# A change to a kernel

A Trainium2 kernel in raw Bass. Each change is traced through the code before it is run; then its result is given, and at the end why.

## The inputs

From the reference program:

~~~python
kernel_name = 'mk_seq_postln_d1_jaxref_r4_a902ff'
_drawn_inputs = setup_inputs
def setup_inputs(seed: int=0):
    np.random.seed(seed)
    _w = jnp.asarray
    def _L0_attn_setup():
        import jax, jax.numpy as jnp
        import numpy as np
        DIM = 256
        N_HEADS = 16
        HEAD_DIM = DIM // N_HEADS
        SCALE = HEAD_DIM ** (-0.5)
        key = jax.random.key(seed)
        k1, k2, k3 = jax.random.split(key, 3)
        x = jax.random.normal(k1, (4, 512, DIM), dtype=jnp.float32)
        w_qkv = jax.random.normal(k2, (DIM, 3 * DIM), dtype=jnp.float32) * DIM ** (-0.5)
        w_proj = jax.random.normal(k3, (DIM, DIM), dtype=jnp.float32) * DIM ** (-0.5)
        b_proj = jnp.zeros((DIM,), dtype=jnp.float32)
        return {'x': x, 'w_qkv': w_qkv, 'w_proj': w_proj, 'b_proj': b_proj}
    _L0_attn_in = _L0_attn_setup()
    def _L0_ffn_setup():
        import jax, jax.numpy as jnp
        import numpy as np
        B, C, D = (2, 512, 256)
        I = 512
        E, K = (8, 2)
        CF = 1.25
        key = jax.random.key(seed)
        k1, k2, k3, k4 = jax.random.split(key, 4)
        scale = 0.02
        return {'hidden_states': jax.random.normal(k1, (B, C, D), jnp.float32), 'Wg': jax.random.normal(k2, (E, D), jnp.float32) * scale, 'W1': jax.random.normal(k3, (E, D, 2 * I), jnp.float32) * scale, 'W2': jax.random.normal(k4, (E, I, D), jnp.float32) * scale}
    _L0_ffn_in = _L0_ffn_setup()
    _d = {'L0_attn_x': _L0_attn_in['x'], 'L0_attn_w_qkv': _L0_attn_in['w_qkv'], 'L0_attn_w_proj': _L0_attn_in['w_proj'], 'L0_attn_b_proj': _L0_attn_in['b_proj'], 'L0_ffn_Wg': _L0_ffn_in['Wg'], 'L0_ffn_W1': _L0_ffn_in['W1'], 'L0_ffn_W2': _L0_ffn_in['W2']}
    _x0 = _d['L0_attn_x']
    _d['L0_attn_x'] = jax.random.normal(jax.random.fold_in(jax.random.key(seed), 1), (32, 512, 256), dtype=_x0.dtype)
    del _x0
    return _d
def setup_inputs(seed=0):
    import zlib
    import numpy as np
    out = dict(_drawn_inputs(seed))
    spreads = {'L0_attn_b_proj': (0.0, 0.1)}
    factors = {'L0_ffn_Wg': 3.652, 'L0_ffn_W1': 3.188, 'L0_ffn_W2': 3.181}
    for name, (base, spread) in spreads.items():
        noise = np.random.default_rng([zlib.crc32(name.encode()), seed]).standard_normal(out[name].shape)
        drawn = base * np.exp(spread * noise) if base else spread * noise
        out[name] = jnp.asarray(drawn.astype(out[name].dtype))
    for name, factor in factors.items():
        out[name] = (out[name] * factor).astype(out[name].dtype)
    return out
~~~

## The kernel

This version passes the check below. Parts that the changes do not touch are left out, as marked.

~~~python
from contextlib import ExitStack
import concourse.bass as bass
from concourse import mybir
P = 128
TILES = 4
SEQ = P * TILES
DIM = 256
KT = DIM // P
HEADS = 16
HD = DIM // HEADS
# ... lines 11 to 18 stand in the diff
ROWS = 3
EXPERTS = 8
TOPK = 2
FF = 512
FT = FF // P
SCALE = HD ** -0.5
EPS = 1e-5
ROW = DIM + 4
C_ID, C_DIFF, C_G1, C_E0 = DIM, DIM + 1, DIM + 2, DIM + 3
COL = 32
# ... lines 29 to 31 left out
BF16 = mybir.dt.bfloat16
U32 = mybir.dt.uint32
ALU = mybir.AluOpType
# ... lines 35 to 50 stand in the diff
def settle(engine, sem):
    engine.sem_inc(sem, 1)
def wait_emptied(engine, s_free, bank_and_value):
    bank, value = bank_and_value
    wait(engine, s_free[bank], value)
class Iteration:
    def __init__(self, pair, odd, n_seq, filling=False):
        self.filling = filling
        self.pair = pair
        self.b = 2 * pair + odd
        self.odd = odd % 2
        self.known = isinstance(pair, int)
        self.n_seq = n_seq
    def on(self, offset):
        return not self.known or 0 <= self.b + offset < self.n_seq
# ... lines 66 to 90 left out
def iterations(engine, n_seq, body, fills=2):
    for b in (-1, 0, 1):
        body(Iteration(b // 2, b % 2, n_seq, b >= 0))
    for first, end in ((1, fills // 2), (fills // 2, n_seq // 2 - 1)):
        if first < end:
            with engine.Fori(first, end) as pair:
                for odd in (0, 1):
                    body(Iteration(pair, odd, n_seq, end == fills // 2))
    for b in range(n_seq - 2, n_seq + 2):
        body(Iteration(b // 2, b % 2, n_seq))
QUARTERS, BLOCK = P // 32, 32
# ... lines 102 to 112 stand in the diff
        self.raw2 = raw[:, KT * 2 * FF:KT * 2 * FF + half].rearrange("p (k d) -> p k d", k=FT)
        self.w1_rows = w1.rearrange("e (a k i) f -> e a i k f", a=QUARTERS, i=BLOCK)
        self.w2_rows = w2.rearrange("e (k p) d -> e p k d", p=P)
    def load(self, engine, e, s_raw):
        for a in range(QUARTERS):
# ... lines 118 to 125 stand in the diff
    cap = table.shape[0] // EXPERTS
    per = cap // SEQ
    assert cap % SEQ == 0 and per % 2 == 0 and per <= n_seq - 2
# ... lines 129 to 131 left out
    with ExitStack() as ctx:
        def sb(name, shape, dt=F32):
            return ctx.enter_context(nc.sbuf_tensor(name, shape, dt))
        def psum(name, shape):
            return ctx.enter_context(nc.psum_tensor(name, shape, F32))
        def sem(name):
            return ctx.enter_context(nc.semaphore(name))
        ps_rows = [psum(f"ps_rows{i}", [P, SEQ]) for i in range(ROWS)]
        ps_cols = [psum(f"ps_cols{i}", [P, SEQ]) for i in range(2)]
        ps_pv = psum("ps_pv", [P, SEQ])
        ps_round = [psum(f"ps_round{i}", [P, SEQ]) for i in range(2)]
        ident = sb("ident", [P, P])
        before = sb("before", [P, P], BF16)
        ones = sb("ones", [P, P], BF16)
        half = sb("half", [P, TILES])
        number = sb("number", [P, EXPERTS])
        w_in = sb("w_in", [P, KT, 3 * DIM])
        w_qk_hi = sb("w_qk_hi", [P, KT, 4, P], F32R)
        w_qk_lo = sb("w_qk_lo", [P, KT, 4, P], F32R)
        w_v_hi = sb("w_v_hi", [P, KT, DIM], F32R)
        w_v_lo = sb("w_v_lo", [P, KT, DIM], F32R)
        w_out = sb("w_out", [P, KT, DIM])
# ... lines 154 to 160 stand in the diff
        x_t_hi = sb("x_t_hi", [P, KT, SEQ], F32R)
        x_t_lo = sb("x_t_lo", [P, KT, SEQ], F32R)
        qk_hi = [sb(f"qk_hi{i}", [P, 4, SEQ], F32R) for i in range(2)]
        qk_lo = [sb(f"qk_lo{i}", [P, 4, SEQ], F32R) for i in range(2)]
        v = [sb(f"v{i}", [P, TILES, HEADS, HD + 1]) for i in range(2)]
        q_stack, k_stack = stacks[:GROUPS], stacks[GROUPS:]
        peak = [sb(f"peak{i}", [P, UNITS]) for i in range(2)]
        peak_parts = [sb(f"peak_parts{i}", [P, 2 * UNITS], F32R) for i in range(2)]
        peak_rows = [sb(f"peak_rows{i}", [2 * UNITS, P]) for i in range(2)]
        pv = sb("pv", [P, SEQ])
        rsum = sb("rsum", [P, UNITS])
        o = sb("o", [P, TILES, DIM])
        o_t = sb("o_t", [P, KT, SEQ])
        y = sb("y", [P, TILES, DIM])
# ... lines 175 to 181 left out
        logit = sb("logit", [P, TILES, EXPERTS])
# ... lines 183 to 186 left out
        both = sb("both", [P, TILES, EXPERTS])
# ... lines 188 to 202 left out
        s_zero = sem("s_zero")
        s_pad = sem("s_pad")
        s_weights = sem("s_weights")
        s_wqk = sem("s_wqk")
        s_blank = sem("s_blank")
# ... lines 208 to 210 left out
        s_xb = sem("s_xb")
        s_stack = [sem(f"s_stack{g}") for g in range(GROUPS)]
        s_aug = [sem(f"s_aug{g}") for g in range(GROUPS)]
        s_rows = sem("s_rows")
        s_max = sem("s_max")
        s_phi = sem("s_phi")
# ... lines 217 to 240 left out
        block = ctx.enter_context(nc.Block())
        @block.sync
        def _(sp):
            sp.dma_start(xs[0][:].rearrange("p t c -> p (t c)"), x_rows[0]).then_inc(s_x[0], 16)
            sp.dma_start(w_in[:], w_qkv.rearrange("(k p) n -> p k n", p=P)).then_inc(s_weights, 16)
            sp.dma_start(w_out[:], w_proj.rearrange("(k p) n -> p k n", p=P)).then_inc(s_weights, 16)
# ... lines 247 to 253 stand in the diff
                    g, off = (s + 1) % 4, 0 if s < 3 else 1
                    if it.on(off):
                        wait(sp, s_cols, (b + (off - 1)) * 64 + (UNITS * (g + 1)))
# ... lines 257 to 275 stand in the diff
                        sp.dma_start(x1_rows[b - 2], row[it.odd][:, :, 0:DIM]).then_inc(s_y, 16)
                    if s == 3 and it.on(2) and not (it.known and b < 0):
                        wait(sp, s_xb, b + 1)
                        settle(sp, s_waited_sp)
                        if it.on(0):
                            sp.wait_ge(s_full, it.full("xT1", -1))
                            settle(sp, s_waited_sp)
                        sp.dma_start(xs[it.odd][:].rearrange("p t c -> p (t c)"), x_rows[b + 2]).then_inc(s_x[it.odd], 16)
                    if s == 3 and it.known and b == n_seq:
                        sp.wait_ge(s_pv, n_seq * UNITS)
                        weights.load(sp, 0, s_raw)
                    if it.filling:
                        if it.known:
                            sp.wait_ge(s_blank, 2)
# ... lines 290 to 296 left out
        def _(pool):
# ... lines 298 to 300 left out
            pool.memset(half[:], -0.5).then_inc(s_const, 1)
            pool.memset(blank[:], 0.0).then_inc(s_blank, 1)
# ... lines 303 to 309 left out
            pool.affine_select(out=before[:], in_=before[:], compare_op=ALU.is_gt, fill=0.0, base=0,
                               pattern=[[1, P]], channel_multiplier=-1).then_inc(s_const, 1)
# ... lines 312 to 327 stand in the diff
                for s in range(4):
                    if s == 3:
                        if it.on(-1):
# ... lines 331 to 334 left out
                            pool.tensor_tensor(rstd[:], var_eps[:], half[:], ALU.pow).then_inc(s_pool, 1)
                            pool.wait_ge(s_pool, 2 * b)
                            wait(pool, s_scatter, (b - 2) * (16 * TOPK * TILES))
                            wait(pool, s_y, (b - 2) * 16)
                            settle(pool, s_waited_pool)
                            for t in range(0 if it.known and b == n_seq else TILES):
                                pool.tensor_scalar(row[1 - it.odd][:, t, 0:DIM], y[:, t, :], mv[:, t, 0:1], rstd[:, t:t + 1],
                                                   ALU.subtract, ALU.mult).then_inc(s_x1, 1)
                        if it.on(1):
                            pool.wait_ge(s_x[1 - it.odd], it.pairs(1))
                            if it.on(-1):
                                wait_emptied(pool, s_free, it.emptied("proj1"))
# ... lines 347 to 362 left out
        def _(pe):
            pe.wait_ge(s_weights, 64)
            pe.wait_ge(s_const, 8)
            for k in range(KT):
                last = pe.transpose(ps_round[0][:, k * EXPERTS:(k + 1) * EXPERTS], gate_rows[:, k * P:(k + 1) * P],
                                    ident[0:EXPERTS, 0:EXPERTS])
            last.then_inc(s_gate, 1)
            pe.wait_ge(s_gate, 2)
            pe.wait_ge(s_wqk, 2)
            pe.wait_ge(s_zero, 2)
            def round_(it, name):
# ... lines 374 to 380 left out
                if kind == "peak":
                    pe.wait_ge(s_parts, (b + OFFSET[name]) * GROUPS + (n + 1))
# ... lines 383 to 401 left out
                elif kind == "turn":
                    pe.wait_ge(s_pvout, (b + OFFSET[name]) * GROUPS + (n + 1))
                    for t in range(TILES):
                        last = pe.transpose(ps_m[:, t * P:(t + 1) * P], pv[:, t * P:(t + 1) * P], ident[:])
                elif kind == "oT":
# ... lines 407 to 409 left out
                    for t in range(TILES):
                        last = pe.transpose(ps_m[:, t * P:(t + 1) * P], o[:, t, n * P:(n + 1) * P], ident[:])
                elif kind == "proj":
                    if n == 0:
                        result_of("oT1")
                    for t in range(2):
                        for k in range(KT):
                            tok = slice((2 * n + t) * P, (2 * n + t + 1) * P)
                            last = pe.matmul(ps_m[:, t * DIM:(t + 1) * DIM], o_t[:, k, tok], w_out[:, k, :],
                                             start=k == 0, stop=k == KT - 1)
                elif kind == "x1T":
                    pe.wait_ge(s_x1, (b - 1) * TILES)
                    for t in range(TILES):
                        last = pe.transpose(ps_m[:, t * P:(t + 1) * P], row[it.odd][:, t, n * P:(n + 1) * P], ident[:])
                elif kind == "logit":
                    result_of("x1T1")
                    for h in range(2):
                        for k in range(KT):
                            c = COL * (KT * h + k)
                            last = pe.matmul(ps_m[c:c + COL, 0:2 * P].rearrange("p (c q) -> p c q", c=2), gate_t[:, k, :],
                                             x1_t[:, k, :].rearrange("p (c h q) -> p h c q", c=2, h=2)[:, h],
                                             start=True, stop=True)
                elif kind == "logitT":
                    result_of("logit")
                    for c in range(2):
                        last = pe.transpose(ps_m[:, c * P:(c + 1) * P], logit_t[:, c * P:(c + 1) * P], ident[:])
                else:
                    pe.wait_ge(s_route, (b - 2) * ROUTE + COUNTED)
                    pe.matmul(ps_m[:, 0:EXPERTS], before[:], row_count[:], start=True, stop=False)
                    last = pe.matmul(ps_m[:, 0:EXPERTS], ones[:], carry[:], start=False, stop=True)
                last.then_inc(s_full, 1)
            def body(it):
                b = it.b
                for s in range(4):
# ... lines 444 to 463 stand in the diff
                            g, off = ((s + 2) % 4, -1 if s < 2 else 0) if t >= 0 else ((s + 1) % 4, -1 if s < 3 else 0)
                            t %= TILES
                            if it.on(off):
                                if t == 0:
                                    wait(pe, s_pvout, (b + off) * GROUPS + g)
                                pe.wait_ge(s_exp, (b + off) * 64 + (16 * g + HG * (t + 1)))
                                par = (it.odd + off) % 2
                                for h in range(HG):
# ... lines 472 to 480 stand in the diff
            def body(it):
                b = it.b
                def full(name):
                    act.wait_ge(s_full, it.full(name))
# ... lines 485 to 501 stand in the diff
                            act.copy(x_t_hi[:, n, :], ps_m[:]).then_inc(s_xhi, 1)
                        elif kind == "qk":
                            full(name)
                            act.copy(qk_hi[(it.odd + 1) % 2][:, n, :], ps_m[:]).then_inc(s_hi, 1)
                        elif kind == "v":
                            copy_out(name, v[(it.odd + 1) % 2][:, 2 * n:2 * n + 2, :, 0:HD],
                                     ps_m[:].rearrange("p (t h d) -> p t h d", t=2, h=HEADS))
                        elif kind == "oT":
                            copy_out(name, o_t[:, n, :], ps_m[:])
                        elif kind == "x1T":
                            copy_out(name, x1_t[:, n, :], ps_m[:])
                        elif kind == "logit":
                            copy_out(name, logit_t[:], ps_m[:, 0:2 * P])
                for s in range(4):
                    for j in range(UNITS):
                        if j == 2:
                            g, off = (s + 1) % 4, -1 if s < 3 else 0
                            if it.on(off):
                                act.wait_ge(s_pv, (b + off) * 16 + (4 * g + 4))
                                before_ = {0: ("turn0", -1), 1: ("turn1", 0), 2: ("turn2", 0), 3: ("turn3", 0)}[s]
# ... lines 522 to 529 stand in the diff
                                wait(act, s_pv, (b + off) * 16 + (4 * g + j // HG - 1))
# ... lines 531 to 538 stand in the diff
            iterations(act, n_seq, body)
            act.wait_ge(s_raw, LOADED)
            act.wait_ge(s_cols, n_seq * ALL)
            for raw_w, hi, _ in weights.pieces(0):
# ... lines 543 to 559 stand in the diff
            split_weights(lambda hi, lo, raw: dve.tensor_tensor(lo, raw, hi.bitcast(F32),
                                                                ALU.subtract)).then_inc(s_wqk, 1)
            dve.wait_ge(s_gate, 1)
            dve.wait_ge(s_zero, 1)
            dve.tensor_copy(gate_t[:, :, 0:EXPERTS],
                            ps_round[0][:, 0:KT * EXPERTS].rearrange("p (k e) -> p k e", k=KT)).then_inc(s_gate, 1)
            for i in range(2):
                dve.memset(v[i][:, :, :, HD:HD + 1], 1.0)
            dve.memset(ps_pv[:], 0.0)
            dve.memset(carry[:], 0.0)
            dve.memset(count[:, 0, :], 0.0).then_inc(s_zero, 1)
            def body(it):
# ... lines 572 to 574 left out
                def turn_sums(name, g):
                    full(name)
                    ps_m = ps_round[it.bank(name)]
                    parts = ps_m[:].rearrange("p (u d) -> p u d", d=32)
                    dve.reciprocal(rsum[:], parts[:, :, HD]).then_inc(s_rsum, 1)
                def turn(name, g):
                    beta = b + OFFSET[name]
                    ps_m = ps_round[it.bank(name)]
                    dve.wait_ge(s_rsum, beta * GROUPS + (g + 1))
# ... lines 584 to 588 left out
                def low_part(n):
                    par = (it.odd + 1) % 2
# ... lines 591 to 594 left out
                def low_x(n):
                    dve.wait_ge(s_xhi, (b + 1) * KT + (n + 1))
                    bank = it.bank(f"xT{n}")
                    dve.tensor_tensor(x_t_lo[:, n, :], ps_round[bank][:], x_t_hi[:, n, :].bitcast(F32),
                                      ALU.subtract).then_inc(s_free[bank], 1)
                def project(n):
# ... lines 601 to 604 left out
                    if n == 0:
                        wait(dve, s_x1, beta * TILES)
# ... lines 607 to 623 left out
                def route_top():
# ... lines 625 to 628 left out
                    wait_emptied(dve, s_free, it.emptied("logitT"))
# ... lines 630 to 656 left out
                def route_place():
# ... lines 658 to 662 left out
                def route_own():
                    wait_emptied(dve, s_free, it.emptied("place"))
# ... lines 665 to 675 left out
                def route_sum():
                    wait(dve, s_scatter, (b - 2) * (16 * TOPK * TILES))
# ... lines 678 to 680 left out
                def route_gates(n):
# ... lines 682 to 690 left out
                    else:
                        link(dve.tensor_tensor(row[it.odd][:, :, C_DIFF], g0[:], row[it.odd][:, :, C_G1], ALU.subtract))
                        dve.tensor_copy(row[it.odd][:, :, C_E0], chosen[:, 0, :])
# ... lines 694 to 704 stand in the diff
                for s in range(4):
                    for j in range(UNITS):
                        if (s, j) in route and it.on(-2):
                            route[s, j][0](*route[s, j][1:])
                        if it.on(0):
                            n = s * UNITS + j
# ... lines 711 to 737 stand in the diff
                    dve.wait_ge(s_pool, 2 * b)
                    dve.wait_ge(s_scatter, (b - 2) * (16 * TOPK * TILES))
                    dve.wait_ge(s_y, (b - 2) * 16)
                    for t in range(TILES):
                        dve.tensor_scalar(row[1 - it.odd][:, t, 0:DIM], y[:, t, :], mv[:, t, 0:1], rstd[:, t:t + 1],
                                          ALU.subtract, ALU.mult).then_inc(s_x1, 1)
            iterations(dve, n_seq, body)
            for i, (raw_w, hi, lo) in enumerate(weights.pieces(0)):
                dve.wait_ge(s_whi, i + 1)
                dve.tensor_tensor(lo, raw_w, hi.bitcast(F32), ALU.subtract).then_inc(s_wlo, 1)
def experts(nc, table, weights, x1_dram):
    cap = table.shape[0] // EXPERTS
    per = cap // SEQ
# ... lines 751 to 756 left out
    with ExitStack() as ctx:
        def sb(name, shape, dt=F32):
            return ctx.enter_context(nc.sbuf_tensor(name, shape, dt))
        def psum(name, shape):
            return ctx.enter_context(nc.psum_tensor(name, shape, F32))
        def sem(name):
            return ctx.enter_context(nc.semaphore(name))
        ps_hid = [psum(f"ps_hid{i}", [P, 2, SEQ]) for i in range(2)]
# ... lines 765 to 770 left out
        w1_hi, w1_lo, w2_hi, w2_lo = weights.w1_hi, weights.w1_lo, weights.w2_hi, weights.w2_lo
# ... lines 772 to 780 left out
        s_rows = [sem(f"s_rows{i}") for i in range(2)]
# ... lines 782 to 801 left out
            def __init__(self, e, par, lead, half, odd, last=False):
                self.e, self.par, self.lead, self.half, self.odd, self.last = e, par, lead, half, odd, last
                self.n = half * 2 + odd
                self.first = isinstance(half, int) and self.n == 0
                self.final_expert = isinstance(e, int) and e == EXPERTS - 1
# ... lines 807 to 826 left out
        def _(sp):
            def load_rows(odd, n):
                for a in range(QUARTERS):
                    sp.dma_start(quarters[odd][a * BLOCK:(a + 1) * BLOCK], chunk_x[n, a]).then_inc(s_rows[odd], 16)
                sp.dma_start(meta_rows[odd][:], chunk_meta[n]).then_inc(s_rows[odd], 16)
            load_rows(0, 0)
            load_rows(1, 1)
            def body(k):
                if k.lead and k.odd and not k.final_expert:
                    wait(sp, s_w, k.e * W_PIECES)
# ... lines 837 to 847 left out
        def _(pool):
            def add_out(buf, n):
                pool.wait_ge(s_scaled, n * TILES + TILES)
                wait(pool, s_add, n * ADDED)
# ... lines 852 to 856 left out
            def body(k):
                if not k.first:
                    add_out(1 - k.odd, k.n - 1)
                if k.lead and k.odd and not k.final_expert:
                    pool.wait_ge(s_raw, k.e * LOADED + LOADED)
                    wait(pool, s_out, k.e * per)
                    settle(pool, s_waited_pool)
                    for i, (raw, hi, lo) in enumerate(weights.pieces(1 - k.par)):
                        pool.tensor_copy(hi, raw).then_inc(s_whi, 1)
                        pool.wait_ge(s_whi, k.e * W_PIECES + (i + 1))
                        pool.tensor_tensor(lo, raw, hi.bitcast(F32), ALU.subtract).then_inc(s_w, 1)
# ... lines 868 to 870 left out
        def _(pe):
            def hidden(c, f):
                wait(pe, s_mul, c.n * FT + (f - 1))
                for part in range(2):
                    cols = slice(part * FF + f * P, part * FF + (f + 1) * P)
# ... lines 876 to 882 stand in the diff
            def output(par, buf, n):
                wait(pe, s_scaled, n * TILES)
                pe.wait_ge(s_hlo, n * FT + FT)
                for t in range(TILES):
                    i = 0
                    for f in range(FT):
                        for hh, w in ((h_hi, w2_hi), (h_hi, w2_lo), (h_lo, w2_hi)):
                            last = pe.matmul(ps_out[:, t, :], hh[buf][:, f, t * P:(t + 1) * P], w[par][:, f, :],
                                             start=i == 0, stop=i == 3 * FT - 1)
                            i += 1
                last.then_inc(s_out, 1)
            def body(k):
                if k.lead and not k.odd:
                    wait(pe, s_w, k.e * W_PIECES)
# ... lines 897 to 906 left out
        def _(act):
# ... lines 908 to 911 left out
            def gelu(c, f):
                act.wait_ge(s_hid, c.n * FT + (f + 1))
                act.activation(act_in[f % 2][:], ps_hid[f % 2][:, 0, :], ACT.Gelu).then_inc(s_gelu, 1)
            def high_h(c, f):
                if f == 0:
                    wait(act, s_out, c.n - 1)
                act.wait_ge(s_mul, c.n * FT + (f + 1))
                act.copy(h_hi[c.odd][:, f, :], hid[f % 2][:]).then_inc(s_hhi, 1)
            def scale(buf, n):
                act.wait_ge(s_out, n + 1)
                act.wait_ge(s_meta, n + 1)
                wait(act, s_add, n * ADDED - ADDED)
# ... lines 924 to 943 left out
        def _(dve):
            dve.memset(expert_no[:], -1.0).then_inc(s_eno, 1)
            def turn(buf, n, loads):
                dve.wait_ge(s_rows[buf], loads)
# ... lines 948 to 951 left out
            def low_x(buf, n):
                for k in range(KT):
                    dve.wait_ge(s_xhi, n * KT + (k + 1))
                    dve.tensor_tensor(x_lo[buf][:, k, :], turned[:, k, :], x_hi[buf][:, k, :].bitcast(F32),
                                      ALU.subtract).then_inc(s_xlo, 1)
# ... lines 957 to 994 left out
def final_norm(nc, y_dram, out_dram):
# ... lines 996 to 999 left out
    with ExitStack() as ctx:
        def sb(name, shape, dt=F32):
            return ctx.enter_context(nc.sbuf_tensor(name, shape, dt))
# ... lines 1003 to 1010 left out
        half = sb("fhalf", [P, TILES])
# ... lines 1012 to 1028 left out
        def _(sp):
            def body(i, r, q):
                wait(sp, s_norm, i * TILES - (RING_Y - 1) * TILES)
# ... lines 1032 to 1045 left out
        def _(pool):
            pool.memset(half[:], -0.5).then_inc(s_half, 1)
            pool.wait_ge(s_half, 1)
            def body(i, r, q):
                pool.wait_ge(s_bn, i * 8 + 8)
                wait(pool, s_norm, i * TILES - (RING_Y - 1) * TILES)
# ... lines 1052 to 1054 left out
                pool.tensor_tensor(rstd[r][:], var_eps[r][:], half[:], ALU.pow).then_inc(s_rstd, 1)
            rings(pool, body)
        @block.vector
        def _(dve):
            def statistics(i, r, q):
# ... lines 1060 to 1066 left out
            def normalise(i, r, q):
                dve.wait_ge(s_rstd, i + 1)
                wait(dve, s_store[r], q * 16)
# ... lines 1070 to 1072 left out
            def body(i, r, q):
                statistics(i, r, q)
# ... lines 1075 to 1083 left out
def transformer_layer(nc, x, w_qkv, w_proj, b_proj, w_gate, w1, w2, out):
    n_tokens = x.shape[0] * x.shape[1]
    cap = n_tokens * TOPK * 5 // 4 // EXPERTS
# ... lines 1087 to 1095 stand in the diff
_INS = ["L0_attn_x", "L0_attn_w_qkv", "L0_attn_w_proj", "L0_attn_b_proj", "L0_ffn_Wg", "L0_ffn_W1", "L0_ffn_W2"]
def kernel(**inputs):
    import concourse.bacc as _bacc
# ... lines 1099 to 1111 left out
~~~

## The check

Each version is built for the chip and then run in the instruction-level simulator with its race detector on. The run must end, and the outputs must be finite and agree with the reference within bounds. A version can fail by a data race, a semaphore race, a deadlock, NaN or inf, wrong values, a read of memory that it has not written, or a refusal by the build. The simulator fills memory that was never written with NaN and refuses most reads of bytes that still belong to an earlier tile. The race detector takes semaphore waits and drains, with what follows from them, as order. Queue order serves between TensorE's matmuls and transposes, except in the row-tile case below; on another engine it does not order a compute instruction's write after an earlier compute instruction's read, whatever the distance. It also counts as data races, when nothing orders them, two engines on one PSUM bank and 32-partition quadrant, reads included; two matmuls from different row tiles of one tiling mode into one bank and quadrant; and two Pool instructions in which different Q7 cores both read or both write the same 16 partitions, the cores being counted from each operand's start partition. A wait on an engine's compute instruction covers its earlier compute instructions. Most reads of SBUF or PSUM bytes last written under another tensor's name are refused, padding included.

## Change 1, to the kernel above

~~~diff
--- before.py
+++ after.py
@@ -11,8 +11,11 @@
 GROUPS = 4
 HG = HEADS // GROUPS
 GP = HG * HD
-STACK = 4 * HD
+TERMS = 3
+STACK = TERMS * HD
 AUG = 2
+HALF = P // 2
+PAIRS = HG // 2
 UNITS = HG * TILES
 ALL = GROUPS * UNITS
 RING = 8
@@ -35,16 +38,18 @@
 ACT = mybir.ActivationFunctionType
 AX = mybir.AxisListType
 ROUNDS = [
-    (0, 1, "x1T0", -2), (0, 3, "x1T1", -2), (0, 5, "peak3", -1), (0, 7, "turn1", -1), (0, 9, "xT0", 1),
-    (0, 11, "logit", -2), (0, 13, "xT1", 1), (0, 15, "logitT", -2),
-    (1, 3, "qk0", 1), (1, 5, "peak0", 0), (1, 7, "turn2", -1), (1, 11, "qk1", 1), (1, 15, "qk2", 1),
-    (2, 1, "place", -2), (2, 3, "qk3", 1), (2, 5, "peak1", 0), (2, 7, "turn3", -1), (2, 11, "oT0", -1), (2, 13, "oT1", -1),
-    (2, 15, "proj0", -1),
-    (3, 3, "proj1", -1), (3, 5, "peak2", 0), (3, 7, "turn0", 0), (3, 11, "v0", 1), (3, 15, "v1", 1),
+    (0, 1, "xT0", 1), (0, 1, "xT1", 1), (0, 5, "peak3", -1), (0, 5, "turn1", -1), (0, 9, "x1T0", -2),
+    (0, 9, "x1T1", -2), (0, 13, "logit", -2),
+    (1, 1, "logitT", -2), (1, 1, "qk0", 1), (1, 5, "peak0", 0), (1, 5, "turn2", -1), (1, 9, "qk1", 1), (1, 13, "qk2", 1),
+    (2, 1, "place", -2), (2, 1, "qk3", 1), (2, 5, "peak1", 0), (2, 5, "turn3", -1), (2, 9, "v0", 1), (2, 13, "oT0", -1),
+    (2, 13, "oT1", -1),
+    (3, 1, "proj0", -1), (3, 5, "peak2", 0), (3, 5, "turn0", 0), (3, 9, "proj1", -1), (3, 13, "v1", 1),
 ]
 NAMES = [r[2] for r in ROUNDS]
 OFFSET = {r[2]: r[3] for r in ROUNDS}
-AT = {(r[0], r[1]): r[2] for r in ROUNDS}
+AT = {(s, j): [r[2] for r in ROUNDS if r[:2] == (s, j)] for s in range(4) for j in range(UNITS)}
+def rows_unit(j):
+    return 1 - j % 2, j // (2 * TILES), j % (2 * TILES) // 2
 def wait(engine, sem, value):
     if not isinstance(value, int) or value > 0:
         engine.wait_ge(sem, value)
@@ -102,11 +107,11 @@
 LOADED = 16 * (QUARTERS + 1)
 W_PIECES = 3
 class Weights:
-    def __init__(self, stacks, probs, w1, w2):
+    def __init__(self, stacks, w2_buf, probs, w1, w2):
         flat = [stack[:].rearrange("p h n -> p (h n)") for stack in stacks]
         half = FT * DIM
-        self.w1_hi, self.w1_lo = [[flat[i + j].rearrange("p (k f) -> p k f", k=KT) for j in range(2)] for i in (0, 2)]
-        self.w2_hi, self.w2_lo = [[flat[4 + j][:, i * half:(i + 1) * half].rearrange("p (k d) -> p k d", k=FT)
+        self.w1_hi, self.w1_lo = [[flat[i + j:i + j + KT] for j in (0, 2 * KT)] for i in (0, KT)]
+        self.w2_hi, self.w2_lo = [[w2_buf[:, 2 * j + i].rearrange("p (k d) -> p k d", k=FT)
                                    for j in range(2)] for i in range(2)]
         raw = probs[:].rearrange("p r n -> p (r n)")
         self.raw1 = raw[:, 0:KT * 2 * FF].rearrange("p (k f) -> p k f", k=KT)
@@ -118,8 +123,8 @@
             engine.dma_start(self.raw1[a * BLOCK:(a + 1) * BLOCK], self.w1_rows[e, a]).then_inc(s_raw, 16)
         engine.dma_start(self.raw2, self.w2_rows[e]).then_inc(s_raw, 16)
     def pieces(self, par):
-        return [(self.raw1[:, 0], self.w1_hi[par][:, 0], self.w1_lo[par][:, 0]),
-                (self.raw1[:, 1], self.w1_hi[par][:, 1], self.w1_lo[par][:, 1]),
+        return [(self.raw1[:, 0], self.w1_hi[par][0], self.w1_lo[par][0]),
+                (self.raw1[:, 1], self.w1_hi[par][1], self.w1_lo[par][1]),
                 (self.raw2, self.w2_hi[par], self.w2_lo[par])]
 def attention(nc, x, w_qkv, w_proj, b_proj, w_gate, x1_dram, table, stacks, probs, weights):
     n_seq = x.shape[0]
@@ -154,7 +159,6 @@
         bias = sb("bias", [P, DIM])
         gate_rows = sb("gate_rows", [EXPERTS, DIM])
         gate_t = sb("gate_t", [P, KT, COL])
-        zero_rows = sb("zero_rows", [2 * UNITS, P])
         blank = sb("blank", [P, TILES, ROW])
         xs = [sb(f"xs{i}", [P, TILES, DIM]) for i in range(2)]
         xb = [sb(f"xb{i}", [P, TILES, DIM]) for i in range(2)]
@@ -247,7 +251,6 @@
             sp.dma_start(gate_rows[:], w_gate).then_inc(s_weights, 16)
             sp.dma_start(bias[:], b_proj.rearrange("(a n) -> a n", a=1).to_broadcast([P, DIM])).then_inc(s_weights, 16)
             sp.dma_start(xs[1][:].rearrange("p t c -> p (t c)"), x_rows[1]).then_inc(s_x[1], 16)
-            sp.wait_ge(s_zero, 1)
             def body(it):
                 b = it.b
                 for s in range(4):
@@ -257,19 +260,23 @@
                         settle(sp, s_waited_sp)
                         wait_emptied(sp, s_free, it.emptied("qk3", off - 1))
                         if it.known and b + off == 0:
-                            sp.wait_ge(s_pad, 3 * g + 3)
+                            sp.wait_ge(s_pad, 2 * g + 2)
                         par = (it.odd + off) % 2
-                        m, part = g // 2, slice(GP * (g % 2), GP * (g % 2) + GP)
+                        m, first = g // 2, GP * (g % 2)
                         hi, lo = qk_hi[par], qk_lo[par]
-                        for r, (a, c) in enumerate([(hi, hi), (lo, hi), (hi, lo), (lo, lo)]):
-                            rows = slice(HD * r, HD * r + HD)
-                            sp.dma_start(q_stack[g][rows].bitcast(F32), a[part, m, :].bitcast(F32)).then_inc(s_stack[g], 16)
-                            sp.dma_start(k_stack[g][rows].bitcast(F32), c[part, 2 + m, :].bitcast(F32)).then_inc(s_stack[g], 16)
-                        sp.dma_start(q_stack[g][STACK:STACK + AUG].bitcast(F32), zero_rows[:]).then_inc(s_stack[g], 16)
+                        for half_ in range(2):
+                            part = slice(first + half_ * (GP // 2), first + (half_ + 1) * (GP // 2))
+                            for r, (a, c) in enumerate([(hi, hi), (lo, hi), (hi, lo)]):
+                                rows = slice(HALF * half_ + HD * r, HALF * half_ + HD * (r + 1))
+                                sp.dma_start(q_stack[g][rows].bitcast(F32), a[part, m, :].bitcast(F32)).then_inc(s_stack[g], 16)
+                                sp.dma_start(k_stack[g][rows].bitcast(F32), c[part, 2 + m, :].bitcast(F32)).then_inc(s_stack[g], 16)
                     g, off = (s - 1) % 4, 0 if s > 0 else -1
                     if it.on(off):
                         wait_emptied(sp, s_free, it.emptied(f"peak{g}"))
-                        sp.dma_start(q_stack[g][STACK:STACK + AUG].bitcast(F32), peak_rows[g % 2][:]).then_inc(s_aug[g], 16)
+                        for half_ in range(2):
+                            rows = slice(HALF * half_ + STACK, HALF * half_ + STACK + AUG)
+                            sp.dma_start(q_stack[g][rows].bitcast(F32),
+                                         peak_rows[g % 2][half_ * UNITS:(half_ + 1) * UNITS]).then_inc(s_aug[g], 16)
                     if s == 0 and it.on(-2):
                         wait(sp, s_x1, (b - 1) * TILES)
                         settle(sp, s_waited_sp)
@@ -312,16 +319,14 @@
             pool.wait_ge(s_blank, 1)
             pool.memset(blank[:].bitcast(U32)[:, :, C_ID:C_ID + 1], FAR).then_inc(s_blank, 1)
             for g in range(GROUPS):
-                if g == 0:
-                    pool.wait_ge(s_blank, 2)
-                else:
-                    pool.wait_ge(s_pad, 3 * g)
-                pool.memset(k_stack[g][STACK:].bitcast(F32), 0.0).then_inc(s_pad, 1)
-                pool.wait_ge(s_pad, 3 * g + 1)
-                pool.memset(k_stack[g][STACK:STACK + AUG].bitcast(F32), 1.0).then_inc(s_pad, 1)
-                pool.wait_ge(s_pad, 3 * g + 2)
-                pool.memset(q_stack[g][STACK:].bitcast(F32), 0.0).then_inc(s_pad, 1)
-            pool.wait_ge(s_pad, 3 * GROUPS)
+                for half_ in range(2):
+                    rows = slice(HALF * half_ + 32, HALF * half_ + HALF)
+                    if g + half_ == 0:
+                        pool.wait_ge(s_blank, 2)
+                    else:
+                        pool.wait_ge(s_pad, 2 * g + half_)
+                    pool.memset(k_stack[g][rows].bitcast(F32), 1.0).then_inc(s_pad, 1)
+            pool.wait_ge(s_pad, 2 * GROUPS)
             pool.wait_ge(s_weights, 64)
             def body(it):
                 b = it.b
@@ -444,20 +449,22 @@
                     for j in range(UNITS):
                         if it.on(0):
                             if j == 0:
-                                pe.wait_ge(s_stack[s], (b + 1) * (16 * 9))
+                                pe.wait_ge(s_stack[s], (b + 1) * (16 * 4 * TERMS))
                             n = s * UNITS + j
                             last_use = n - ROWS if n >= ROWS else (ALL - 1 - (ALL - 1 - n) % ROWS) - ALL
                             wait(pe, s_max, b * ALL + (last_use + 1))
-                            t, h = j % TILES, j // TILES
-                            pe.matmul(ps_rows[n % ROWS][:], q_stack[s][:, h, t * P:(t + 1) * P],
-                                      k_stack[s][:, h, :], start=True, stop=True).then_inc(s_rows, 1)
+                            half_, h, t = rows_unit(j)
+                            part = slice(HALF * half_, HALF * half_ + STACK)
+                            pe.matmul(ps_rows[n % ROWS][:], q_stack[s][part, h, t * P:(t + 1) * P],
+                                      k_stack[s][part, h, :], start=True, stop=True).then_inc(s_rows, 1)
                         g, off = (s + 2) % 4, -1 if s < 2 else 0
                         if it.on(off):
                             if j == 0:
-                                pe.wait_ge(s_aug[g], (b + (off + 1)) * 16)
+                                pe.wait_ge(s_aug[g], (b + (off + 1)) * 32)
                             wait(pe, s_exp, (b + off) * 64 + (16 * g + j - 1))
-                            t, h = j // HG, j % HG
-                            pe.matmul(ps_cols[j % 2][:], k_stack[g][:, h, t * P:(t + 1) * P], q_stack[g][:, h, :],
+                            t, h, half_ = j // HG, j % HG // 2, j % 2
+                            part = slice(HALF * half_, HALF * half_ + STACK + AUG)
+                            pe.matmul(ps_cols[j % 2][:], k_stack[g][part, h, t * P:(t + 1) * P], q_stack[g][part, h, :],
                                       start=True, stop=True).then_inc(s_cols, 1)
                         if j % HG == 1:
                             t = j // HG - 1
@@ -472,9 +479,9 @@
                                     last = pe.matmul(ps_pv[32 * h:32 * h + HD + 1, :], v[par][:, t, HG * g + h, :],
                                                      probs[:, (HG * t + h) % RING, :], start=t == 0, stop=t == TILES - 1)
                                 last.then_inc(s_pv, 1)
-                        name = AT.get((s, j))
-                        if name and it.on(OFFSET[name]):
-                            round_(it, name)
+                        for name in AT[s, j]:
+                            if it.on(OFFSET[name]):
+                                round_(it, name)
             iterations(pe, n_seq, body)
         @block.scalar
         def _(act):
@@ -485,17 +492,16 @@
                 def copy_out(name, out, in_):
                     full(name)
                     act.copy(out, in_).then_inc(s_free[it.bank(name)], 1)
-                def empty(s, j):
-                    name = AT.get((s, j))
-                    if name and it.on(OFFSET[name]):
+                def empty(name):
+                    if it.on(OFFSET[name]):
                         ps_m = ps_round[it.bank(name)]
                         kind, n = name.rstrip("0123"), int(name[-1]) if name[-1].isdigit() else 0
                         if kind == "peak":
                             beta = b + OFFSET[name]
                             if n >= 2:
-                                act.wait_ge(s_aug[n - 2], (beta + 1) * 16)
+                                act.wait_ge(s_aug[n - 2], (beta + 1) * 32)
                             else:
-                                wait(act, s_aug[n + 2], beta * 16)
+                                wait(act, s_aug[n + 2], beta * 32)
                             copy_out(name, peak_rows[n % 2][:], ps_m[0:2 * UNITS, 0:P])
                         elif kind == "xT":
                             full(name)
@@ -522,8 +528,8 @@
                                 if not it.known or (it.b + off) * 4 + g > 0:
                                     act.wait_ge(s_full, it.full(*before_))
                                 act.copy(pv[:], ps_pv[:]).then_inc(s_pvout, 1)
-                        if j:
-                            empty(s, j - 1)
+                        for name in AT[s, j - 1] if j else []:
+                            empty(name)
                         g, off = (s + 2) % 4, -1 if s < 2 else 0
                         if it.on(off):
                             if j % HG == 0:
@@ -531,8 +537,6 @@
                             act.wait_ge(s_cols, (b + off) * 64 + (16 * g + j + 1))
                             act.activation(probs[:, j % RING, :], ps_cols[j % 2][:], ACT.Exp,
                                            scale=SCALE).then_inc(s_exp, 1)
-                        if j == UNITS - 1:
-                            empty(s, j)
                         if s == 2 and j == 2 and it.on(-2):
                             act.wait_ge(s_route, (b - 2) * ROUTE + LED)
                             act.activation(e_lead[:], lead[:], ACT.Exp).then_inc(s_lead, 1)
@@ -543,17 +547,17 @@
                 act.copy(hi, raw_w).then_inc(s_whi, 1)
         @block.vector
         def _(dve):
-            dve.memset(gate_t[:], 0.0)
-            dve.memset(zero_rows[:], 0.0).then_inc(s_zero, 1)
+            dve.memset(gate_t[:], 0.0).then_inc(s_zero, 1)
             dve.wait_ge(s_weights, 64)
             def split_weights(part):
                 for m in range(4):
                     for g in range(2):
                         for k in range(KT):
-                            raw = w_in[:, k, m * P + g * GP:m * P + (g + 1) * GP].rearrange("p (h r) -> p r h", h=HG)
+                            raw = w_in[:, k, m * P + g * GP:m * P + (g + 1) * GP].rearrange("p (h a r) -> p a r h",
+                                                                                            h=PAIRS, a=2)
                             cols = slice(g * GP, (g + 1) * GP)
-                            part(*[w[:, k, m, cols].rearrange("p (r h) -> p r h", h=HG) for w in (w_qk_hi, w_qk_lo)],
-                                 raw)
+                            part(*[w[:, k, m, cols].rearrange("p (a r h) -> p a r h", a=2, h=PAIRS)
+                                   for w in (w_qk_hi, w_qk_lo)], raw)
                 return part(w_v_hi[:], w_v_lo[:], w_in[:, :, 2 * DIM:])
             split_weights(lambda hi, lo, raw: dve.tensor_copy(hi, raw)).then_inc(s_wqk, 1)
             dve.wait_ge(s_wqk, 1)
@@ -694,11 +698,11 @@
                         link(dve.tensor_copy(row[it.odd][:].bitcast(U32)[:, :, C_ID], token[:]))
                         linked()
                         dve.tensor_scalar(token[:], token[:], float(SEQ), None, ALU.add).then_inc(s_slot, 1)
-                norm = {(3, 0): (project, 0), (3, 3): (statistics, 0), (3, 4): (aggregates, 0),
-                        (3, 5): (project, 1), (3, 6): (statistics, 1), (3, 7): (aggregates, 1)}
-                route = {(1, 3): (route_top,), (1, 4): (route_experts,), (1, 6): (route_chosen,), (1, 7): (route_hot,),
-                         (1, 10): (route_both,), (1, 11): (route_count, 1), (1, 12): (route_count, 2),
-                         (1, 14): (route_count, 3), (1, 15): (route_total,), (2, 3): (route_place,),
+                norm = {(3, 3): (project, 0), (3, 4): (statistics, 0), (3, 5): (aggregates, 0),
+                        (3, 11): (project, 1), (3, 12): (statistics, 1), (3, 13): (aggregates, 1)}
+                route = {(1, 2): (route_top,), (1, 4): (route_experts,), (1, 5): (route_chosen,), (1, 6): (route_hot,),
+                         (1, 8): (route_both,), (1, 9): (route_count, 1), (1, 10): (route_count, 2),
+                         (1, 12): (route_count, 3), (1, 13): (route_total,), (2, 3): (route_place,),
                          (2, 4): (route_own,), (2, 6): (route_pos,), (2, 7): (route_slots,), (2, 10): (route_sum,),
                          (2, 11): (route_gates, 0), (2, 12): (route_gates, 1), (2, 14): (route_gates, 2),
                          (2, 15): (route_gates, 3)}
@@ -711,27 +715,30 @@
                             dve.wait_ge(s_rows, b * ALL + (n + 1))
                             if j == 0:
                                 wait(dve, s_parts, b * GROUPS + (s - 1))
-                            dve.tensor_reduce(peak[s % 2][:, j:j + 1], ps_rows[n % ROWS][:], AX.X, ALU.max,
+                            half_, h, t = rows_unit(j)
+                            u = (half_ * PAIRS + h) * TILES + t
+                            dve.tensor_reduce(peak[s % 2][:, u:u + 1], ps_rows[n % ROWS][:], AX.X, ALU.max,
                                               negate=True).then_inc(s_max, 1)
                         g, off = (s - 1) % 4, 0 if s > 0 else -1
                         if j in (1, 2) and it.on(off):
-                            parts = peak_parts[g % 2]
+                            parts = peak_parts[g % 2][:].rearrange("p (a r u) -> p a r u", a=2, r=AUG)
+                            heads = peak[g % 2][:].rearrange("p (a u) -> p a u", a=2)
                             if j == 1:
                                 if not it.known or (b + off, g) >= (0, 2):
                                     dve.wait_ge(s_full, it.full(f"peak{(g - 2) % 4}", -1 if g in (0, 3) else 0))
                                 dve.wait_ge(s_max, b * ALL + s * UNITS)
-                                dve.tensor_copy(parts[:, 0:UNITS], peak[g % 2][:]).then_inc(s_phi, 1)
+                                dve.tensor_copy(parts[:, :, 0], heads).then_inc(s_phi, 1)
                             else:
                                 dve.wait_ge(s_phi, b * GROUPS + s)
-                                dve.tensor_tensor(parts[:, UNITS:], peak[g % 2][:], parts[:, 0:UNITS].bitcast(F32),
+                                dve.tensor_tensor(parts[:, :, 1], heads, parts[:, :, 0].bitcast(F32),
                                                   ALU.subtract).then_inc(s_parts, 1)
-                        if j in (8, 9) and it.on(-1 if s < 3 else 0):
-                            (turn_sums if j == 8 else turn)(f"turn{(s + 1) % 4}", (s + 1) % 4)
-                        low = {(1, 5): 0, (1, 13): 1, (2, 0): 2, (2, 5): 3}
+                        if j in (6, 7) and it.on(-1 if s < 3 else 0):
+                            (turn_sums if j == 6 else turn)(f"turn{(s + 1) % 4}", (s + 1) % 4)
+                        low = {(1, 3): 0, (1, 11): 1, (1, 15): 2, (2, 3): 3}
                         if it.on(1) and (s, j) in low:
                             low_part(low[s, j])
-                        if it.on(1) and s == 0 and j in (11, 15):
-                            low_x((j - 11) // 4)
+                        if it.on(1) and s == 0 and j in (3, 4):
+                            low_x(j - 3)
                         if (s, j) in norm and it.on(-1):
                             norm[s, j][0](norm[s, j][1])
                 if it.known and b == n_seq:
@@ -876,7 +883,7 @@
                     i = 0
                     for k in range(KT):
                         for w, xx in ((w1_hi, x_hi), (w1_lo, x_hi), (w1_hi, x_lo)):
-                            last = pe.matmul(ps_hid[f % 2][:, part, :], w[c.par][:, k, cols], xx[c.odd][:, k, :],
+                            last = pe.matmul(ps_hid[f % 2][:, part, :], w[c.par][k][:, cols], xx[c.odd][:, k, :],
                                              start=i == 0, stop=i == 3 * KT - 1)
                             i += 1
                 last.then_inc(s_hid, 1)
@@ -1087,9 +1094,10 @@
     x1 = nc.dram_tensor("x1", [n_tokens, DIM], F32).ap()
     table = nc.dram_tensor("expert_rows", [EXPERTS * cap, ROW], F32).ap()
     with ExitStack() as ctx:
-        stacks = [ctx.enter_context(nc.sbuf_tensor(f"stack{i}", [P, HG, SEQ], F32R)) for i in range(2 * GROUPS)]
+        stacks = [ctx.enter_context(nc.sbuf_tensor(f"stack{i}", [P, PAIRS, SEQ], F32R)) for i in range(2 * GROUPS)]
+        w2_buf = ctx.enter_context(nc.sbuf_tensor("w2_buf", [P, 4, FT * DIM], F32R))
         probs = ctx.enter_context(nc.sbuf_tensor("probs", [P, RING, SEQ], F32))
-        weights = Weights(stacks, probs, w1, w2)
+        weights = Weights(stacks, w2_buf, probs, w1, w2)
         attention(nc, x, w_qkv, w_proj, b_proj, w_gate, x1, table, stacks, probs, weights)
         experts(nc, table, weights, x1)
     final_norm(nc, x1, out.rearrange("b s c -> (b s) c"))
~~~

### Trace

1. The hunks, in order.
 - Constants: STACK goes from 64 to 48 (TERMS=3). HALF=64 and PAIRS=2 are new.
 - ROUNDS has new slots at j=1,5,9,13, some with two rounds. AT becomes lists. `rows_unit` is new.
 - Weights: w1 goes to lists of flat stacks, w2 to `w2_buf`. `pieces` follows.
 - `zero_rows` and SP's `s_zero` wait go.
 - SP stack loads: 12 DMAs per group. Aug loads: 2 DMAs per group.
 - Pool: 8 memsets of `k_stack`, and `s_pad` totals 8.
 - PE: row-half matmuls into `ps_rows` and `ps_cols`, a loop over rounds, waits of 192 and 32.
 - ACT: `empty(name)`, `s_aug` scaled by 32, and the empty at j=15 goes.
 - DVE: weight permutation, norm/route/turn/low slots, `peak` columns, layout of `peak_parts`.
 - Experts: w1 indexed `[par][k]`. Allocation: stacks [P,2,512], `w2_buf` [P,4,1024].

2. Does the head permutation hold? The raw columns are read as `"p (h a r) -> p a r h"`, so the head in a group is 2h+a. They land at column 32a+2r+h. SP takes partitions `first + half_*32` and 32 onward into 16 rows by 2 pairs, so source 2r+h becomes row r, pair h. Both sides hold 32*512 = 16*2*512 elements. The cols matmul uses `h, half_ = j % HG // 2, j % 2`, which is head 2h+half = j%4. The pv matmul reads `probs[:, (HG * t + h) % RING` with v head HG*g+h, the same head. Closed. The raw view has three free dimensions, and the Trainium skill's VectorE operand page gives tensor_tensor three 3-D patterns. Its SBUF page describes an operand's later dims as steps along the partition, with dim 0 separate, so three free steps fit.

3. Are the products complete? q rows are hi, lo, hi and k rows are hi, hi, lo: hi·hi + lo·hi + hi·lo. The dropped lo·lo is second order in the F32R rounding, far below what bounds would notice. Rows and cols matmuls use the same terms, and the peak cancels in the softmax ratio anyway.

4. Peaks. `rows_unit(j)`: j=0 gives (1,0,0), j=1 (0,0,0), j=7 (0,0,3), j=8 (1,1,0), j=15 (0,1,3). All 16 units appear once. Column u=(half*2+h)*4+t. `peak_parts` as (a r u) gives transposed rows 16a+8r+4h+t. The aug DMA takes rows 16*half to 16*half+15 into 2 rows of 1024: row r, pair h, token 128t+p. 16*128 = 2*2*512. Matches.

5. Unwritten bytes? The rows matmul reads rows 0-47 and 64-111, all written by the 12 DMAs. The cols matmul reads to 49 and 113. k rows 48,49 come from the memset over 32-63 (and 96-127) of 1.0, and its rows 32-47 are overwritten by the r=2 DMA after `sp.wait_ge(s_pad, 2 * g + 2)`. q rows 48,49 come from the aug DMA. Zeros are no longer needed, since the rows matmul stops at row 48. Each memset starts at 32 or 96 and spans 32 partitions. Closed.

6. Counts. Stack: 2 halves * 3 * 2 = 12 DMAs = 192 = `16 * 4 * TERMS`. Aug: 2*16 = 32, in PE and in ACT alike. Could the next iteration's DMAs raise these early? SP first waits `s_cols` for the previous use of that group, and PE passed its own wait before those cols. `s_pad`: increments 1..8, waits 2g+half, end 8. `s_zero`: `gate_t` memset gives 1, `count` memset gives 2; PE waits 2. SP no longer reads `zero_rows`. Closed.

7. Does the aug DMA race with the last cols reading rows 48,49? SP issued the stack load of the same group one step earlier behind `wait(sp, s_cols, ...)`, and SP runs in order, so every such read is finished.

8. Row tiles are the new hazard. `ps_rows[n % 3]`: uses n and n-3 have opposite halves, so different row tiles hit one bank, and the Trainium skill's PSUM page reports a collision unless software orders them. PE first waits `s_max >= b*64 + last_use + 1`; for n=3 this is DVE's reduce of n=0, itself behind `s_rows`. At the wrap, n=0 gives last_use=-1 (n=63, bank 0), n=1 gives -3 (n=61, bank 1), n=2 gives -2 (n=62, bank 2). All ordered. `ps_cols[j % 2]` takes half j%2, so each bank keeps one row tile, and `s_exp` orders reuse as well. Bases 0 and 64 with 48 or 50 rows fit 64-row tiles. Closed by the `s_max` wait.

9. Can the new round order deadlock? There are 25 rounds before and after. A middle trip, each bank's previous round and who empties it:
 - xT0 (0,1) after proj1, DVE (3,11). xT1 after v1, ACT (3,14). peak3 (0,5) after xT0, DVE (0,3). turn1 after xT1, DVE (0,4). x1T0 (0,9) after peak3, ACT (0,6). x1T1 after turn1, DVE (0,7). logit (0,13) after x1T0, ACT (0,10).
 - logitT (1,1) after x1T1. qk0 after logit, ACT (0,14). peak0 (1,5) after logitT, DVE (1,2). turn2 after qk0, DVE (1,3). qk1 (1,9) after peak0. qk2 (1,13) after turn2, DVE (1,7).
 - place (2,1) after qk1, DVE (1,11). qk3 after qk2, DVE (1,15), which needs PE only up to (1,15). peak1 after place, DVE (2,3). turn3 after qk3, DVE (2,3). v0 (2,9) after peak1. oT0 (2,13) after turn3. oT1 after v0, ACT (2,10).
 - proj0 (3,1) after oT0, ACT (2,14). peak2 after oT1. turn0 after proj0, DVE (3,3). proj1 (3,9) after peak2. v1 (3,13) after turn0, DVE (3,7).
 Every emptying lies in an earlier slot. Edge trips b=-1, 0, 1, n_seq-1, n_seq, n_seq+1 follow likewise: at n_seq, oT0 follows place, DVE (2,3), and oT1 follows turn3. The bodies of `bank`, `full` and `emptied` are left out.

10. Data inputs of moved rounds. place needs COUNTED; route_total is at (1,13), before (2,1). oT0 needs o from turn3, DVE (2,7). The copy of v0 into `v[(it.odd + 1) % 2]` overwrites what sequence b-1 reads; its last pv matmul is at PE (2,1), and ACT waits for v0's `s_full` at (2,9), later on PE, whose matmuls complete in order. xT overwrites `x_t_hi` after v1 the same way. x1T0 at (0,9) keeps its `s_x1` wait.

11. Did DVE lose an ordering wait? project 0, statistics 0, aggregates 0 now stand in adjacent slots, the spacing project 1 had already. route_hot to route_both still has turn's `s_rsum` wait between. The `rsum` rewrite follows the `s_max` self-wait at j=1. The lines inside the route functions are partly left out; their call order is unchanged.

12. Experts. Parity 0 uses flat 0-1 (hi) and 2-3 (lo), parity 1 uses 4-5 and 6-7. `w2_buf` slots are 0,1 and 2,3. Each flat is 1024 = 2*FF wide. All are written under their own tensor names before the read. Stacks shrink 32 KiB and `w2_buf` adds 16 KiB, so space falls.

13. ACT's `AT[s, j - 1]` reaches slots 0-14, and no round sits at 15, so none is missed.

14. No fault was found. The riskiest access is the alternating row tile in `ps_rows`, closed by `wait(pe, s_max, b * ALL + (last_use + 1))`. What remains is the unseen round arithmetic and route waits. The forecast is a pass.

Verdict before the run: it passes the check (chance of passing: 84 in 100).

### Result

The version passed the check. It also gave the right result on a Trainium2 chip.

## Why change 1 passed

A near version failed with a data race:

~~~text
RaceCondition: Serialization hazard (Pool instruction with Q7 core 0 writing SBUF partitions 96-111 then Pool instruction with Q7 core 6 writing SBUF partitions 96-111): the earlier instruction is Pool instruction #23 and engine Pool is only synchronized with Pool instructions through #22 when the current instruction issues; two Q7 cores both reading, or both writing, the same 16 SBUF partitions at the same time can corrupt data and hang the Pool engine (seen on trn2 hardware). Make the Pool engine wait for the earlier instruction's completion before it issues the current one.
Earlier instruction:
[cut]
~~~

From that version to this one:

~~~diff
--- before.py
+++ after.py
@@ -327,4 +327,5 @@
                         pool.wait_ge(s_pad, 2 * g + half_)
                     pool.memset(k_stack[g][rows].bitcast(F32), 1.0).then_inc(s_pad, 1)
+            pool.wait_ge(s_pad, 2 * GROUPS)
             pool.wait_ge(s_weights, 64)
             def body(it):
~~~

The easiest place to break is the end of Pool's setup. The change cuts the fills into eight memsets over `slice(HALF * half_ + 32, HALF * half_ + HALF)`, so the last one (`g` 3, `half_` 1) starts at partition 96. By the message's rule, Q7 cores count from the operand's start partition: core 0 writes 96-111. A following Pool instruction that starts at partition 0 writes those partitions with core 6. Nothing orders the cores without a wait or an explicit drain.

Inside the loop, `pool.wait_ge(s_pad, 2 * g + half_)` orders each memset after the previous one, and its largest value is 7. The eighth memset is covered only by `pool.wait_ge(s_pad, 2 * GROUPS)`, value 8. The near version lacks exactly that line. The message fits: the earlier write is #23, and Pool is synchronized only through #22. The earlier instruction is thus likely the eighth memset; the later one likely stands in the left-out body, since the message is cut before naming either. `pool.wait_ge(s_weights, 64)` counts DMAs and says nothing about a memset.

Elsewhere, the alternating row tiles in `ps_rows` are held apart by `wait(pe, s_max, b * ALL + (last_use + 1))`.

The trace in hindsight. The forecast was right. Step 8 settled the row-tile risk. The Pool risk was met only as a count in step 6, "waits 2g+half, end 8"; the start-96 core numbering was never tested against the code, so that reason is missing.

Step 7 is false in "one step earlier": group g's stack load is at s = g-1 and its aug DMA at s = g+1, two steps apart; its ordering holds. Step 11 is false in "still has turn's `s_rsum` wait between" for every trip: at b = n_seq+1 `it.on(-2)` holds and `it.on(-1)` does not, so no turn runs. Its sentence that the `rsum` rewrite follows the `s_max` self-wait at j=1 is also false for every trip: at b = n_seq, s = 1 and 2, `it.on(off)` with `off` 0 is false, so that wait is not issued, while `turn_sums` runs under `it.on(-1)`.

Steps 9 and 11 rested partly on left-out lines. The pass settles their order for the simulator, and the correct chip output supports it.

To carry over. When Pool fills are re-cut to start at another partition, recount the Q7 cores from each start, and check that a wait covers the last fill before the next Pool instruction with a different start.
